# A change to a kernel

A Trainium2 kernel in raw Bass. Each change is traced through the code before it is run; then its result is given, and at the end why.

## The inputs

From the reference program:

~~~python
kernel_name = 'mk_decoder_preln_d2_seqx_r8_4beb38'
~~~

The reference program's inputs, by name, type and shape:

~~~text
x: float32 [4, 256, 256]
ctx_512: float32 [4, 1601, 64]
L0_attn_Wk: float32 [256, 256]
L0_attn_Wv: float32 [256, 256]
L0_attn_Wr: float32 [256, 256]
L0_attn_Wo: float32 [256, 256]
L0_attn_time_decay: float32 [16, 16]
L0_attn_time_first: float32 [16, 16]
L0_xattn_Wq: float32 [2048, 256]
L0_xattn_w_kc_q: float32 [16, 128, 192]
L0_xattn_w_kc_kv: float32 [16, 128, 64]
L0_xattn_W_qr: float32 [16, 192, 64]
L0_xattn_W_kr: float32 [16, 64, 64]
L0_xattn_Wo: float32 [256, 2048]
L0_ffn_gate_weight: float32 [8, 256]
L0_ffn_w1: float32 [8, 256, 256]
L0_ffn_w2: float32 [8, 256, 256]
L1_attn_w_qkv: float32 [3072, 256]
L1_attn_w_o: float32 [256, 2048]
L1_attn_qn_g: float32 [128]
L1_attn_qn_b: float32 [128]
L1_attn_kn_g: float32 [128]
L1_attn_kn_b: float32 [128]
L1_xattn_Wq: float32 [256, 256]
L1_xattn_Wkv_expand: float32 [512, 64]
L1_xattn_Wout: float32 [256, 256]
L1_ffn_router_w: float32 [16, 256]
L1_ffn_router_bias: float32 [16]
L1_ffn_Wu: float32 [16, 256, 128]
L1_ffn_Wg: float32 [16, 256, 128]
L1_ffn_Wd: float32 [16, 128, 256]
L1_ffn_Su: float32 [1, 256, 256]
L1_ffn_Sg: float32 [1, 256, 256]
L1_ffn_Sd: float32 [1, 256, 256]
~~~

## The kernel

This version passes the check below. Parts that the changes do not touch are left out, as marked.

~~~python
from contextlib import ExitStack
import numpy as np
import concourse.bass as bass
from concourse import mybir
P = 128
F32 = mybir.dt.float32
F32R = mybir.dt.float32r
BF16 = mybir.dt.bfloat16
ALU = mybir.AluOpType
ACT = mybir.ActivationFunctionType
AX = mybir.AxisListType.X
LN_EPS = 1e-5
B, T, C = 4, 256, 256
NT = B * T // P
KC = C // P
HALF = 512
L = 1601
LT = (L + P - 1) // P
LREST = L - (LT - 1) * P
D = 64
H = 16
PAIRS = H // 2
# ... lines 23 to 28 left out
class PsumBanks:
# ... lines 30 to 32 left out
        self.taken = {e: 0 for e in emptied}
# ... lines 34 to 47 left out
    def emptied(self, key):
        _, by, n = self.jobs[key]
# ... lines 50 to 54 left out
def decoder(nc, x, ctx_512, L0_attn_Wk, L0_attn_Wv, L0_attn_Wr, L0_attn_Wo, L0_attn_time_decay, L0_attn_time_first,
# ... lines 56 to 60 left out
    with ExitStack() as ctx:
        base = [nc.sbuf_base]
        def sb(name, shape, dt=F32):
            return ctx.enter_context(nc.sbuf_tensor(name, shape, dt))
        def sem(name):
            return ctx.enter_context(nc.semaphore(name))
        X = sb("X", [P, NT, C])
        ident = sb("ident", [P, P])
# ... lines 69 to 71 left out
        ones = sb("ones", [P, P])
        pool_tick = sb("pool_tick", [P, 8])
        arena = nc.sbuf_base
        room = nc.sbuf_usable_end - arena
        def at(name, offset, shape, dt=F32):
            size = int(np.prod(shape[1:])) * 4
            assert offset + size <= room, (name, offset + size, room)
            return nc.alloc_sbuf_tensor_at(name, shape, dt, offset=arena + offset)
# ... lines 80 to 83 left out
        PS = ctx.enter_context(nc.psum_tensor("PS", [P, 8 * 512], F32))
# ... lines 85 to 96 left out
        KVR = at("KVR", 91168, [P, B, LT, D])
# ... lines 98 to 100 left out
        DUP = at("DUP", 192768, [P, LT, 2 * D])
# ... lines 102 to 111 left out
        WkrT = at("WkrT", 24576, [D, H * D])
        x_woT = at("x_woT", 28672, [P, H, C])
        W1 = at("W1", 65536, [P, KC, H * QW])
        W2 = at("W2", 112672, [P, PAIRS, 2, 256])
        cosq = at("cosq", 129056, [P, 3, HALF])
        sinq = at("sinq", 135200, [P, 3, HALF])
        zc = at("zc", 141344, [P, 2, 3, HALF])
        zs = at("zs", 153632, [P, 2, 3, HALF])
        qlo = [at("qlo0", 165920, [P, HALF], F32R), at("qlo1", 199424, [P, HALF], F32R)]
# ... lines 121 to 135 stand in the diff
        f_w2 = at("f_w2", 16384, [P, E0, KC, C])
        f_rev = at("f_rev", 36352, [P, NT, E1])
        f_tri = at("f_tri", 37376, [P, P])
        f_l = at("f_l", 38400, [P, NT, E1])
# ... lines 140 to 223 left out
        q_moved = [sem("query_low_parts_moved_even"), sem("query_low_parts_moved_odd")]
# ... lines 225 to 245 left out
        phase_ended = sem("phase_ended")
# ... lines 247 to 260 left out
        wqr_shift = sem("wqr_shifted")
        q_high = sem("query_high_parts")
        dup_ready = sem("kv_duplicated")
# ... lines 264 to 280 stand in the diff
        comb_ready = sem("combine_ready")
        sq_ready = sem("squares_ready")
        m_part = sem("rotated_parts")
# ... lines 284 to 286 left out
        si_ready = sem("sums_inverted")
        sn_ready = sem("softmax_ready")
        mask_set = sem("causal_mask_ready")
# ... lines 290 to 307 stand in the diff
        def expert(w, e):
            return w[:, e, :] if len(w.shape) == 3 else w[:, e, :, :].rearrange("p k i -> p (k i)")
        A_UNITS = [(b, g, st) for b in range(B) for g in range(HKV) for st in range(2)]
# ... lines 311 to 313 left out
        def ended(eng, n):
            eng.drain().then_inc(phase_ended, 1)
            eng.wait_ge(phase_ended, 4 * (n + 1))
        @block.tensor
        def _(pe):
# ... lines 319 to 323 left out
            def mm(o, a, b, start=True, stop=True, **kw):
                return nc.tensor.matmul(o, a, b, start=start, stop=stop, **kw)
# ... lines 326 to 419 left out
            def q_job(n):
# ... lines 421 to 423 left out
                for c, r in enumerate((zc, zs)):
                    mm(ps[0:64, :], W2[:, p, c, 0:64], r[:, s, 0, :], c == 0, False, skip_group_check=True)
                    mm(ps[64:128, :], W2[:, p, c, 192:256], r[:, s, 2, :], c == 0, False, skip_group_check=True)
                for c, r in enumerate((zc, zs)):
                    last = mm(ps, W2[:, p, c, 64:192], r[:, s, 1, :], False, c == 1, skip_group_check=True)
                last.then_inc(filled, 1)
            wait_ht(1)
            z_jobs(0)
            for n in range(2 * PAIRS):
                if n + 1 < 2 * PAIRS:
# ... lines 434 to 512 stand in the diff
            turn_x(2)
            ended(pe, 4)
            pe.wait_ge(moe0_loaded, 16 * 5)
# ... lines 516 to 524 left out
            def rank0():
# ... lines 526 to 528 left out
                mm(ps[:, 0:NT * E0], ones[:, :], f_pre[:, :, 0:E0], False, True).then_inc(filled, 1)
            def up0(n, it):
                e, cols = n // 2, slice(n % 2 * HALF, (n % 2 + 1) * HALF)
# ... lines 532 to 696 left out
            def up1(key, by, i, n):
                e, cols = n // 2, slice(n % 2 * HALF, (n % 2 + 1) * HALF)
# ... lines 699 to 725 left out
        def _(act):
            steps = [0]
            def link(ins):
                steps[0] += 1
                ins.then_inc(act_step, 1)
                act.wait_ge(act_step, steps[0])
# ... lines 732 to 751 left out
            nc.scalar.activation(r_dec[:, :], r_dec[:, :], ACT.Exp, scale=-1.0).then_inc(decay_exp, 1)
            link(nc.scalar.activation(r_tf[:, :], r_tf[:, :], ACT.Exp))
            ht_out(0)
            for ct in range(KC):
                for half in range(2):
                    cols = slice(half * HALF, (half + 1) * HALF)
                    act.wait_ge(*banks.emptied(("kvr", 0, ct, half)))
                    nc.scalar.activation(r_w[:, ct, cols], r_w[:, ct, cols], ACT.Exp).then_inc(w_exp, 1)
            for ct in range(KC):
                for half in range(2):
                    cols = slice(half * HALF, (half + 1) * HALF)
                    ps = banks.take(("kvr", 2, ct, half), "act")
                    act.wait_ge(*banks.filled(("kvr", 2, ct, half)))
                    nc.scalar.activation(r_sig[:, ct, cols], ps, ACT.Sigmoid).then_inc(emptied["act"], 1)
# ... lines 766 to 770 left out
            for g in range(2):
                for kc in range(KC):
                    act.wait_ge(*banks.filled(("ht", 1, g, kc)))
                    nc.scalar.activation(z_HTh[:, g, kc, :], banks.bank(("ht", 1, g, kc)), ACT.Copy).then_inc(x_high1, 1)
# ... lines 775 to 778 left out
            nc.scalar.activation(*wqr_half(1), ACT.Copy).then_inc(wqr_shift, 1)
            for g in range(2):
                copy_out(("wkr", g), WkrT[:, g * HALF:(g + 1) * HALF], lambda ps: ps[0:D, :])
# ... lines 782 to 784 left out
            for n in range(2 * PAIRS):
                p, half = n // 2, n % 2
                act.wait_ge(*banks.filled(("q", p, half)))
                for s in range(2):
                    rows = slice(s * D, (s + 1) * D)
# ... lines 790 to 837 stand in the diff
            copy_out(("gT", 0), g_T[:, 0, :], lambda ps: ps[:, 0:E0])
            copy_out(("gT", 1), g_T[:, 1, :], lambda ps: ps[:, 0:E0])
            for half in range(2):
                for kc in range(KC):
                    cols = slice(half * HALF, (half + 1) * HALF)
                    nc.scalar.activation(f_HTh[:, kc, cols], HT[2][:, kc, cols], ACT.Copy).then_inc(x_high0, 1)
            def weights_high(e):
                if e >= 3:
                    act.wait_ge(*banks.filled(("d0", 2 * e - 5, 1)))
                for i, w in enumerate((f_w1, f_w2)):
                    nc.scalar.activation(f_wh[:, e % 3, i, :], expert(w, e), ACT.Copy).then_inc(w_high0, 1)
            def gelus(n):
# ... lines 850 to 857 left out
                nc.scalar.activation(f_hh[:, n % 3, :, :], f_h[:, n % 3, :, :], ACT.Copy).then_inc(h_high0, 1)
# ... lines 859 to 861 left out
            for n in range(2 * E0):
# ... lines 863 to 865 left out
                if n == 0:
                    act.wait_ge(e_shift, 1)
                    nc.scalar.activation(f_e[:, :, 0:E0], f_b[:, :, 0:E0], ACT.Exp).then_inc(e_exp, 1)
# ... lines 869 to 881 left out
            def scaled(n):
                act.wait_ge(hinv_ready, n + 1)
                act.wait_ge(m_sum, n + 1)
                for h in range(4):
                    m1 = a_m1[:, n % 6, h * P:(h + 1) * P]
                    ins = nc.scalar.activation(m1, m1, ACT.Copy, scale=a_ss[:, n % 4, h:h + 1])
# ... lines 888 to 905 left out
            def softmax_units(tag, units, base_n, scale):
                for k in range(len(units) + 3):
                    if k < len(units):
# ... lines 909 to 914 left out
                        for i in range(st + 1):
                            ps = banks.take((tag, "s", k, i), "act")
                            for j in range(per):
                                h = i * per + j
                                ins = nc.scalar.activation(s_sc[:, k % 4, h, 0:nk], ps[:, j * nk:(j + 1) * nk], ACT.Exp,
                                                           bias=s_nb[:, k % 3, h:h + 1], scale=scale,
                                                           accum_out=s_sm[:, k % 3, h:h + 1])
# ... lines 922 to 983 left out
        def _(dve):
            steps = [0]
            def link(ins):
                steps[0] += 1
                ins.then_inc(dve_step, 1)
                dve.wait_ge(dve_step, steps[0])
# ... lines 990 to 1016 left out
            def added(tag):
                def add(t):
# ... lines 1019 to 1038 left out
            for ct in range(KC):
                for half in range(2):
                    cols = slice(half * HALF, (half + 1) * HALF)
# ... lines 1042 to 1074 left out
            for p in range(PAIRS):
                ps = banks.take(("w2", p), "dve")
                dve.wait_ge(*banks.filled(("w2", p)))
                src = ps.rearrange("p (c w) -> p c w", c=2)
# ... lines 1079 to 1081 left out
                V.tensor_copy(W2[:, p, :, 192:256], src[:, :, 192:256]).then_inc(emptied["dve"], 1)
            ended(dve, 1)
            dve.wait_ge(rope_loaded, 32)
            def rotate(n):
                p, half, s = n // 2, n % 2, n % 2
                for j in range(3):
# ... lines 1088 to 1093 left out
                    V.tensor_tensor(zs[:, s, j, :], ps, sinq[:, j, :], ALU.mult).then_inc(emptied["dve"], 1)
            def lows(n):
# ... lines 1096 to 1098 left out
                if n >= 2:
                    dve.wait_ge(q_moved[s], 32 * (n // 2))
                for i in range(2):
                    rows = slice(i * D, (i + 1) * D)
                    hi = QALL[rows, p, 2 * half:2 * half + 2, i, :].bitcast(F32)
                    ins = V.tensor_tensor(qlo[s][rows, :].rearrange("p (b t) -> p b t", b=2),
                                          ps[rows, :].rearrange("p (b t) -> p b t", b=2), hi, ALU.subtract)
                ins.then_inc(emptied["dve"], 1)
            rotate(0)
            for n in range(2 * PAIRS):
                if n + 1 < 2 * PAIRS:
# ... lines 1110 to 1165 stand in the diff
            def bcast(a, n):
                return a.unsqueeze(2).to_broadcast([P, a.shape[1], n])
            def first_choice(src, E, dst, m):
                link(V.tensor_reduce(f_mx[:, m, :], src, AX, ALU.max))
                link(V.tensor_tensor(f_v[:, :, 0:E], src, bcast(f_mx[:, m, :], E), ALU.is_equal))
                link(V.tensor_tensor(f_v[:, :, 0:E], f_v[:, :, 0:E], f_rev[:, :, 0:E], ALU.mult))
                link(V.tensor_reduce(f_mx[:, 3, :], f_v[:, :, 0:E], AX, ALU.max))
                link(V.tensor_tensor(dst, f_v[:, :, 0:E], bcast(f_mx[:, 3, :], E), ALU.is_equal))
            for half in range(2):
                for kc in range(KC):
                    cols = slice(half * HALF, (half + 1) * HALF)
                    dve.wait_ge(x_high0, KC * half + kc + 1)
                    V.tensor_tensor(f_HTl[:, kc, cols], HT[2][:, kc, cols], f_HTh[:, kc, cols].bitcast(F32),
                                    ALU.subtract).then_inc(x_low0, 1)
            def weights_low(e):
                for i, (w, wl) in enumerate(((f_w1, f_w1l), (f_w2, f_w2l))):
                    dve.wait_ge(w_high0, 2 * e + i + 1)
                    V.tensor_tensor(expert(wl, e), expert(w, e), f_wh[:, e % 3, i, :].bitcast(F32),
                                    ALU.subtract).then_inc(w_low0, 1)
# ... lines 1185 to 1191 left out
            V.tensor_tensor(f_b[:, :, 0:E0], lg, bcast(f_mx[:, 0, :], E0), ALU.subtract).then_inc(e_shift, 1)
            link(V.memset(f_pre[:, 0, :], 0.0))
            for t in range(1, NT):
                dve.wait_ge(mask_ready, t - 1) if t > 1 else None
                V.tensor_tensor(f_pre[:, t, 0:E0], f_pre[:, t - 1, 0:E0], f_oh[:, t - 1, 0:E0], ALU.add).then_inc(mask_ready, 1)
# ... lines 1197 to 1205 left out
            def weigh(key, n, e):
# ... lines 1207 to 1210 left out
                for tt in range(2):
                    t = 4 * (n % 2) + 2 * key[2] + tt
                    ins = V.scalar_tensor_tensor(X[:, t, :], ps[:, tt * C:(tt + 1) * C], f_comb[:, t, e:e + 1], X[:, t, :],
# ... lines 1214 to 1246 left out
            def parts(n):
# ... lines 1248 to 1252 left out
                src, m1, m2 = ps.rearrange("p (h d) -> p h d", h=4), m1_of(n), a_m2[:, n % 2, :].rearrange("p (h d) -> p h d", h=4)
# ... lines 1254 to 1275 left out
            def softmax_units(tag, units, base_n, scale, after):
                for k in range(len(units) + 4):
                    if k < len(units):
                        st = units[k][-1]
                        per = 4 // (st + 1)
                        for i in range(st + 1):
                            key = (tag, "s", k, i)
                            dve.wait_ge(*banks.filled(key))
                            ins = V.tensor_reduce(s_mx[:, k % 3, i * per:(i + 1) * per],
# ... lines 1285 to 1310 left out
            for half in range(2):
                for kc in range(KC):
                    cols = slice(half * HALF, (half + 1) * HALF)
# ... lines 1314 to 1349 left out
        def _(pool):
            G = nc.gpsimd
            steps = [0]
            def link(ins):
                steps[0] += 1
                ins.then_inc(pool_step, 1)
                pool.wait_ge(pool_step, steps[0])
            link(G.memset(r_ones[:, :], 1.0))
            G.memset(ones[:, :], 1.0).then_inc(ones_set, 1)
            G.memset(KVR[:, :, LT - 1, :], 0.0).then_inc(kv_cleared, 1)
# ... lines 1360 to 1366 left out
            pool.drain().then_inc(kv_roped, 1)
            ended(pool, 0)
            G.memset(W2[:, :, :, :], 0.0).then_inc(w2_cleared, 1)
            def split(p):
                w = W1[:, :, 3 * P * p:3 * P * (p + 1)]
                link(G.tensor_copy(z_w[p][0][:, :, :], w))
                G.tensor_tensor(z_w[p][1][:, :, :], w, z_w[p][0][:, :, :].bitcast(F32), ALU.subtract).then_inc(w1_split, 1)
# ... lines 1374 to 1376 left out
            def doubled(b):
                for s in range(2):
                    G.tensor_copy(DUP[:, :, s * D:(s + 1) * D], KVR[:, b, :, :]).then_inc(dup_ready, 1)
            doubled(0)
            for p in range(2, PAIRS):
                if p == PAIRS - 1:
                    pool.wait_ge(*banks.filled(("z", 0, 1, 2)))
                split(p)
# ... lines 1385 to 1419 stand in the diff
                pool.wait_ge(gqa_bcast, 16 * 6)
                gain, bias = a_gb[:, 2 * i, :], a_gb[:, 2 * i + 1, :]
                link(G.tensor_tensor(a_gc[:, i, s, :], a_cos[:, s, :], gain, ALU.mult))
                link(G.tensor_tensor(a_gs[:, i, s, 0:64], a_sin[:, s, 0:64], gain[:, 64:128], ALU.mult))
                link(G.tensor_tensor(a_gs[:, i, s, 64:128], a_sin[:, s, 64:128], gain[:, 0:64], ALU.mult))
                link(G.tensor_tensor(a_bt[:, i, s, :], a_cos[:, s, :], bias, ALU.mult))
                link(G.tensor_tensor(a_tmp[:, s, 0:64], a_sin[:, s, 0:64], bias[:, 64:128], ALU.mult))
                link(G.tensor_tensor(a_tmp[:, s, 64:128], a_sin[:, s, 64:128], bias[:, 0:64], ALU.mult))
                link(G.tensor_tensor(a_bt[:, i, s, :], a_bt[:, i, s, :], a_tmp[:, s, :], ALU.add))
                pool.drain().then_inc(tables_ready, 1)
            for n in range(2 * E0):
# ... lines 1431 to 1433 left out
                G.tensor_tensor(f_hl[:, n % 3, :, :], f_h[:, n % 3, :, :], f_hh[:, n % 3, :, :].bitcast(F32),
                                ALU.subtract).then_inc(h_low0, 1)
            ended(pool, 5)
            def rotated(n):
                pool.wait_ge(m_part, n + 1)
                G.tensor_tensor(a_m1[:, n % 6, :], a_m1[:, n % 6, :], a_m2[:, n % 2, :], ALU.add).then_inc(m_sum, 1)
            def biased(n):
# ... lines 1441 to 1443 left out
                G.tensor_tensor(m1, m1, a_bt[:, i, s, :].unsqueeze(1).to_broadcast([P, 4, P]), ALU.add).then_inc(qk_ready, 1)
# ... lines 1445 to 1450 left out
            G.memset(y_v[:, :, :, :, :], 0.0).then_inc(v_cleared, 1)
            def over_sums(n, unit, base_n):
                nk = P * (unit[-1] + 1)
                pool.wait_ge(si_ready, base_n + n + 1)
                for h in range(4):
                    ins = G.tensor_scalar(s_sc[:, n % 4, h, 0:nk], s_sc[:, n % 4, h, 0:nk], s_ri[:, n % 4, h:h + 1], 1.0,
# ... lines 1457 to 1461 left out
            def masked_keys(k, heads=range(8)):
                ct, b = k // B, k % B
                for h in heads:
                    ins = G.tensor_scalar(y_km[:, b, ct, h, :], y_kr[:, ct, b * T:(b + 1) * T], y_hm[:, h:h + 1], 1.0,
# ... lines 1466 to 1485 left out
            for n in range(2 * E1X):
# ... lines 1487 to 1489 left out
                G.tensor_tensor(m_hl[:, n % 3, :], m_h[:, n % 3, :], m_hh[:, n % 3, :].bitcast(F32), ALU.subtract).then_inc(h_low, 1)
            ended(pool, 9)
        @block.sync
        def _(sp):
            xv = x.rearrange("b (t p) c -> (b t) p c", p=P)
            ov = out.rearrange("b (t p) c -> (b t) p c", p=P)
            sp.dma_start(ident[:, :], ident_c).then_inc(consts_loaded, 16)
# ... lines 1497 to 1505 left out
            for b in range(B):
                whole = (LT - 1) * P
                sp.dma_start(KVR[:, b, 0:LT - 1, :], ctx_512[b, 0:whole, :].rearrange("(t p) d -> p t d", p=P)).then_inc(kv_loaded, 16)
                sp.dma_start(KVR[0:LREST, b, LT - 1, :], ctx_512[b, whole:L, :]).then_inc(kv_loaded, 16)
# ... lines 1510 to 1519 left out
            for n in range(2 * PAIRS):
                p, half, s = n // 2, n % 2, n % 2
                sp.wait_ge(*banks.emptied(("q", p, half)))
                for i in range(2):
# ... lines 1524 to 1529 stand in the diff
            sp.dma_start(f_tri[:, :], tri_c).then_inc(moe0_loaded, 16)
            sp.dma_start(f_w1[:, :, :, :], L0_ffn_w1.rearrange("e (k p) i -> p e k i", p=P)).then_inc(moe0_loaded, 16)
            sp.dma_start(f_w2[:, :, :, :], L0_ffn_w2.rearrange("e (k p) i -> p e k i", p=P)).then_inc(moe0_loaded, 16)
            sp.dma_start(a_nat[:, :, :], L1_attn_w_qkv.rearrange("(o p) c -> p o c", p=P)).then_inc(gqa_loaded, 16)
            sp.dma_start(a_wo[:, :, :], L1_attn_w_o.rearrange("(o p) k -> p o k", p=P)).then_inc(gqa_loaded, 16)
            sp.wait_ge(phase_ended, 4 * 5)
            sp.dma_start(a_cos[:, :, :], cos1_c).then_inc(gqa_bcast, 16)
            sp.dma_start(a_sin[:, :, :], sin1_c).then_inc(gqa_bcast, 16)
            for i, a in enumerate((L1_attn_qn_g, L1_attn_qn_b, L1_attn_kn_g, L1_attn_kn_b)):
                sp.dma_start(a_gb[:, i, :], a.partition_broadcast(P)).then_inc(gqa_bcast, 16)
            sp.wait_ge(phase_ended, 4 * 6)
# ... lines 1541 to 1545 left out
            for b in range(B):
                sp.dma_start(y_lat[:, 2 * b:2 * b + 2, :], ctx_512[b, 0:T, :].rearrange("(t p) d -> p t d", p=P)).then_inc(lat_loaded, 16)
# ... lines 1548 to 1561 left out
            sp.wait_ge(phase_ended, 4 * 10)
# ... lines 1563 to 1565 left out
def shape_constants():
# ... lines 1567 to 1573 left out
    half = QW // 2
# ... lines 1575 to 1580 left out
    rows = lambda t: t.reshape(LT, P, D).transpose(1, 0, 2)
# ... lines 1582 to 1586 left out
    rows = lambda t: np.concatenate([t, t], -1).reshape(2, P, P).transpose(1, 0, 2)
# ... lines 1588 to 1600 left out
def kernel(**inputs):
# ... lines 1602 to 1608 left out
    for name in _INS + _CONSTS:
        a = _np.ascontiguousarray(inputs[name] if name in inputs else consts[name])
        arrays[f"in_{name}_dram"] = a
        args.append(nc.dram_tensor(f"in_{name}_dram", a.shape, _mybir.dt.from_np(a.dtype), kind="ExternalInput").ap())
    for i, (shape, dtype) in enumerate(_OUTS):
        dt = _mybir.dt.from_np(_np.dtype(dtype))
        args.append(nc.dram_tensor(f"out_{i}_dram", shape, dt, kind="ExternalOutput").ap())
# ... lines 1616 to 1619 left out
~~~

## The check

Each version is built for the chip and then run in the instruction-level simulator with its race detector on. The run must end, and the outputs must be finite and agree with the reference within bounds. A version can fail by a data race, a semaphore race, a deadlock, NaN or inf, wrong values, a read of memory that it has not written, or a refusal by the build. The simulator fills memory that was never written with NaN and refuses most reads of bytes that still belong to an earlier tile.

## Change 1, to the kernel above

~~~diff
--- before.py
+++ after.py
@@ -121,15 +121,16 @@
         QALL = at("QALL", 0, [P, PAIRS, B, 2, T], F32R)
         z_w = [[at(f"z_w{p}{i}", 8192 * (p or PAIRS - 1) + 3072 * i, [P, KC, 3 * P], F32R) for i in range(2)] for p in range(PAIRS)]
         z_HTh, z_HTl = at("z_HTh", 176384, [P, 2, KC, HALF], F32R), at("z_HTl", 168192, [P, 2, KC, HALF], F32R)
-        KH = [at("KH0", 65536, [P, L + 1], F32R), at("KH1", 80576, [P, L + 1], F32R)]
-        KL = [at("KL0", 71968, [P, L + 1], F32R), at("KL1", 104480, [P, L + 1], F32R)]
-        SC = [[at(f"S{s}{h}", 112672 + 6432 * (2 * s + h), [P, L]) for h in range(2)] for s in range(2)]
-        PT = at("PT", 138432, [P, 2, LT, P])
+        KH = [at("KH0", 65536, [P, L + 1], F32R), at("KH1", 78400, [P, L + 1], F32R)]
+        KL = [at("KL0", 71968, [P, L + 1], F32R), at("KL1", 145152, [P, L + 1], F32R)]
+        PW = [at(f"PW{c}", 104480 + 4096 * c, [P, 2 * HALF]) for c in range(6)] + [at("PW6", 133152, [P, HALF])]
+        ACC = at("ACC", 129056, [P, 2 * HALF])
+        LATE = at("LATE", 124960, [P, 4, HALF])
+        QM = [at(f"QM{i}", 135200 + 2048 * i, [P, HALF], F32R) for i in range(2)]
+        WS = [at(f"WS{i}", 139296 + 2048 * i, [P, HALF]) for i in range(2)]
+        pm = [at(f"pm{i}", 143392 + 128 * i, [P, 2, 2, 4]) for i in range(2)]
+        nm = [at(f"nm{i}", 143456 + 32 * i, [P, 4]) for i in range(2)]
         CTX = at("CTX", 151744, [P, PAIRS, B * T])
-        QC = [at(f"QC{s}", 78400 + 1024 * s, [P, 2, P], F32R) for s in range(2)]
-        mx = at("mx", 80448, [P, 2, 2, 2])
-        sm = at("sm", 80512, [P, 2, 2])
-        ri = at("ri", 80544, [P, 2, 2])
         g_nat = at("g_nat", 34816, [E0, C])
         g_T = at("g_T", 35840, [P, KC, E0])
         f_w1 = at("f_w1", 0, [P, E0, KC, C])
@@ -264,17 +265,21 @@
         kt_full = sem("keys_turned")
         kh_ready = sem("key_high_parts")
         kl_ready = sem("key_low_parts")
-        qc_ready = sem("query_tile_ready")
-        sc_full = sem("scores_filled")
-        sc_out = sem("scores_emptied")
-        p_exp = sem("probs_exponentiated")
-        p_rec = sem("prob_sums_inverted")
-        p_norm = sem("probs_normalised")
-        t_full = sem("turned_filled")
-        t_act = sem("turned_emptied_by_act")
-        t_dve = sem("turned_emptied_by_dve")
-        av_full = sem("context_filled")
-        av_out = sem("context_emptied")
+        rows_set = sem("key_pads_set")
+        qh_moved = [sem(f"query_high_rows_moved_{i}") for i in range(2)]
+        nat_full = sem("plain_scores_filled")
+        nat_read = sem("plain_scores_reduced")
+        mx_ready = sem("query_maxima_ready")
+        mt_full = sem("query_maxima_turned")
+        qm_ready = sem("maximum_rows_ready")
+        st_full = sem("turned_scores_filled")
+        p_ready = sem("weights_exponentiated")
+        ctx_part = sem("context_chunks_added")
+        ctx_read = sem("context_moved_out")
+        acc_step = sem("weights_added_by_pool")
+        sum_ready = sem("weight_sums_by_key_ready")
+        sum_full = sem("weight_sums_filled")
+        norm_done = sem("context_normalised")
         mask_ready = sem("expert_choice_ready")
         e_shift = sem("logits_shifted")
         e_exp = sem("logits_exponentiated")
@@ -290,18 +295,28 @@
         tables_ready = sem("head_rotation_tables_ready")
         m_scaled = sem("rotated_scaled")
         hinv_ready = sem("head_deviations_inverted")
-        TURNED_BY_ACT, TURNED_BY_DVE = (0, 1, 2, 4, 5, 6), (3, 7)
-        def turn_bank(r):
-            return PS[:, (4 + r % 3) * 512:(5 + r % 3) * 512]
-        def turned_out(tile_n, r):
-            by, taken = (t_act, TURNED_BY_ACT) if r in TURNED_BY_ACT else (t_dve, TURNED_BY_DVE)
-            return by, len(taken) * tile_n + taken.index(r) + 1
-        def before(b, v, k):
-            if not isinstance(v, int) or v >= k:
-                return b, v - k
-            return (b - 1, v - k + 2 * PAIRS) if b > 0 else None
-        def turned_part(r):
-            return (P, 4 * (r % 4), 4) if r % 4 < 3 else (LREST, 12, 1)
+        UNITS = B * PAIRS
+        CHUNKS = 7
+        G_ALL = UNITS * CHUNKS
+        LEAD = 9
+        ADDS = 4
+        SLOTS = range(-LEAD, G_ALL + 13)
+        MISC = PS[:, 7 * 512:8 * 512]
+        CTX_BANK = PS[:, 6 * 512:7 * 512]
+        def due(g, after):
+            u, r = divmod(g - after, CHUNKS)
+            return u if r == 0 and 0 <= u < UNITS else None
+        def keys_due(g):
+            u, c = divmod(g, CHUNKS)
+            b, q = divmod(u - 2, PAIRS)
+            return (b + 1, q) if c == 1 and 0 <= q < 4 and 0 <= b < B - 1 else None
+        def key_bank(b, q):
+            n = 7 if b else (7, 4, 5, 6)[q]
+            return PS[:, n * 512:(n + 1) * 512]
+        def plain_bank(n):
+            return (4, 0, 2)[n % 3] if n < CHUNKS else 4
+        def context_at(g):
+            return [k for k in (g - 2, g - 1) if g % 2 and 0 <= k < G_ALL]
         def wqr_half(s):
             swapped, plain = (w[:, :].rearrange("r (h s i) -> r h s i", h=H, s=2) for w in (WqrS, WqrT))
             return swapped[:, :, s, :], plain[:, :, 1 - s, :]
@@ -434,79 +449,96 @@
                     z_jobs(n + 1)
                 q_job(n)
             ended(pe, 2)
-            def keys(b):
+            misc_users = []
+            def misc_taken(sem_read, value):
+                if misc_users:
+                    pe.wait_ge(*misc_users[-1])
+                misc_users.append((sem_read, value))
+            def keys(b, q):
                 pe.wait_ge(dup_ready, 2 * (b + 1))
-                for g in range(4):
-                    if b > 0 and g < 3:
-                        pe.wait_ge(*turned_out(16 * b - 3, (6, 7, 5)[g]))
-                    if g == 3:
-                        pe.wait_ge(kl_ready, 4 * b + 1)
-                    for i, lt in enumerate(range(4 * g, min(4 * g + 4, LT))):
-                        w = P if lt < LT - 1 else LREST
-                        last = nc.tensor.transpose(turn_bank(g)[:, i * P:i * P + w], DUP[0:w, lt, :], ident[0:w, 0:w])
-                    last.then_inc(kt_full, 1)
-            def scores(b, v, st, hd):
-                pe.wait_ge(qc_ready, 16 * b + v + 1)
-                n = 2 * (16 * b + v) + hd
-                for half, chunks in enumerate((((0, 512), (512, 1024)), ((1024, 1536), (1536, L + 1)))):
-                    if not isinstance(n, int) or n > 0:
-                        pe.wait_ge(sc_out, 2 * n - 1 + half)
-                    for a, z in chunks:
-                        mm(PS[:, a:z], QC[st][:, hd, :], KH[b % 2][:, a:z], True, False)
-                        last = mm(PS[:, a:z], QC[st][:, hd, :], KL[b % 2][:, a:z], False, True)
-                    last.then_inc(sc_full, 1)
-            def turns(b, v, st, hd):
-                pe.wait_ge(p_norm, 2 * (16 * b + v) + hd + 1)
-                for i in range(4):
-                    r = 4 * hd + i
-                    if r >= 3:
-                        pe.wait_ge(*turned_out(16 * b + v, r - 3))
-                    elif isinstance(v, int) and v == 14 and b + 1 < B:
-                        pe.wait_ge(kl_ready, 4 * (b + 1) + (4, 2, 3)[r])
-                    elif not isinstance(v, int) or 16 * b + v > 0:
-                        pe.wait_ge(*turned_out(16 * b + v - 1, (6, 7, 5)[r]))
-                    ps = turn_bank(r)
-                    for c, lt in enumerate(range(4 * i, min(4 * i + 4, LT))):
-                        w = P if lt < LT - 1 else LREST
-                        last = nc.tensor.transpose(ps[0:w, c * P:(c + 1) * P], SC[st][hd][:, lt * P:lt * P + w], ident[:, :])
-                    last.then_inc(t_full, 1)
-            def context(b, v, st):
-                pe.wait_ge(t_act, len(TURNED_BY_ACT) * (16 * b + v + 1))
-                pe.wait_ge(t_dve, len(TURNED_BY_DVE) * (16 * b + v + 1))
-                if not isinstance(v, int) or 16 * b + v > 0:
-                    pe.wait_ge(av_out, 16 * b + v)
-                for lt in range(LT):
+                misc_taken(kl_ready, 4 * b + q + 1) if b or q == 0 else None
+                ps = key_bank(b, q)
+                for i, lt in enumerate(range(4 * q, min(4 * q + 4, LT))):
                     w = P if lt < LT - 1 else LREST
-                    for hd in range(2):
-                        last = mm(PS[hd * D:(hd + 1) * D, 3584 + st * P:3584 + (st + 1) * P],
-                                  KVR[0:w, b, lt, :], PT[0:w, hd, lt, :], lt == 0, lt == LT - 1)
-                last.then_inc(av_full, 1)
-            def tile(b, v, st):
-                last, used = before(b, v, 1), before(b, v, 2)
-                scores(b, v, st, 0)
-                if used:
-                    context(*used, st)
-                if last:
-                    turns(*last, 1 - st, 0)
-                scores(b, v, st, 1)
-                if last:
-                    turns(*last, 1 - st, 1)
-            keys(0)
-            for b in range(B):
-                pe.wait_ge(kl_ready, 4 * (b + 1))
-                tile(b, 0, 0)
-                tile(b, 1, 1)
-                with pe.Fori(1, PAIRS - 1) as j:
-                    tile(b, 2 * j, 0)
-                    tile(b, 2 * j + 1, 1)
-                tile(b, 14, 0)
-                if b + 1 < B:
-                    keys(b + 1)
-                tile(b, 15, 1)
-            context(B - 1, 14, 0)
-            for hd in range(2):
-                turns(B - 1, 15, 1, hd)
-            context(B - 1, 15, 1)
+                    last = nc.tensor.transpose(ps[:, i * P:i * P + w], DUP[0:w, lt, :], ident[0:w, 0:w])
+                last.then_inc(kt_full, 1)
+            def plain_scores(n):
+                u, i = divmod(n, CHUNKS)
+                b, p = divmod(u, PAIRS)
+                if n == 0:
+                    pe.wait_ge(rows_set, 1)
+                    for s in range(2):
+                        pe.wait_ge(q_moved[s], 32 * PAIRS)
+                if n >= CHUNKS:
+                    pe.wait_ge(nat_read, n)
+                elif n >= 3:
+                    pe.wait_ge(nat_read, n - 2)
+                if i == 0 and p == 0:
+                    pe.wait_ge(kl_ready, 4 * (b + 1))
+                for h in range(2):
+                    ps = PS[:, (plain_bank(n) + h) * 512:(plain_bank(n) + h + 1) * 512]
+                    for st in range(2) if i == 6 else (i // 3,):
+                        a, z = (0, HALF) if i < 6 else (st * P, st * P + 66)
+                        k0 = 3 * HALF if i == 6 else i % 3 * HALF
+                        last = mm(ps[:, a:z], QALL[h * D:(h + 1) * D, p, b, h, st * P:(st + 1) * P],
+                                  KH[b % 2][h * D:(h + 1) * D, k0:k0 + z - a])
+                last.then_inc(nat_full, 1)
+            def turn_maxima(u):
+                pe.wait_ge(mx_ready, u + 1)
+                misc_taken(qm_ready, u + 1)
+                nc.tensor.transpose(MISC[0:4, 0:P], nm[u % 2][:, :], ident[:, :]).then_inc(mt_full, 1)
+            def turned_scores(g):
+                u, c = divmod(g, CHUNKS)
+                b, p = divmod(u, PAIRS)
+                if c == 0:
+                    pe.wait_ge(qh_moved[u % 2], 32 * (u // 2 + 1))
+                    pe.wait_ge(qm_ready, u + 1)
+                if g >= 2:
+                    pe.wait_ge(p_ready, g - 1)
+                for j in range(2 if c < 6 else 1):
+                    lt = 2 * c + j
+                    w = P if c < 6 else LREST + 1
+                    n = 2 * (g % 2) + j
+                    ps = PS[0:w, n * 512:(n + 1) * 512]
+                    mm(ps, KH[b % 2][:, lt * P:lt * P + w], QALL[:, p, b, :, :], True, False)
+                    last = mm(ps, KL[b % 2][0:68, lt * P:lt * P + w], QM[u % 2][0:68, :], False, True)
+                last.then_inc(st_full, 1)
+            def context(g):
+                u, c = divmod(g, CHUNKS)
+                b = u // PAIRS
+                pe.wait_ge(p_ready, g + 1)
+                if c == 0 and u > 0:
+                    pe.wait_ge(ctx_read, u)
+                for j in range(2 if c < 6 else 1):
+                    lt = 2 * c + j
+                    w = P if c < 6 else LREST
+                    for h in range(2):
+                        last = mm(CTX_BANK[h * D:(h + 1) * D, 0:T], KVR[0:w, b, lt, :],
+                                  PW[c][0:w, j * HALF + h * T:j * HALF + (h + 1) * T], lt == 0, lt == LT - 1)
+                last.then_inc(ctx_part, 1)
+            def weight_sums(u):
+                pe.wait_ge(sum_ready, u + 1)
+                misc_taken(norm_done, u + 1)
+                for h in range(2):
+                    mm(MISC[h * D:(h + 1) * D, 0:T], ones[:, 0:D], WS[u % 2][:, h * T:(h + 1) * T], True, False)
+                for h in range(2):
+                    last = mm(MISC[h * D:(h + 1) * D, 0:T], ones[0:LREST, 0:D], PW[6][0:LREST, h * T:(h + 1) * T], False, True)
+                last.then_inc(sum_full, 1)
+            for q in range(4):
+                keys(0, q)
+            for g in SLOTS:
+                if due(g, -1) is not None:
+                    turn_maxima(due(g, -1))
+                if 0 <= g < G_ALL:
+                    turned_scores(g)
+                if 0 <= g + LEAD < G_ALL:
+                    plain_scores(g + LEAD)
+                for k in context_at(g):
+                    context(k)
+                if keys_due(g):
+                    keys(*keys_due(g))
+                if due(g, 11) is not None:
+                    weight_sums(due(g, 11))
             ended(pe, 3)
             for t in range(NT):
                 out_product(("xo", t), [(CTX[:, p, t * P:(t + 1) * P], U[:, p, :]) for p in range(PAIRS)])
@@ -790,48 +822,38 @@
                     src = banks.bank(("q", p, half))[rows, :].rearrange("p (b t) -> p b t", b=2)
                     nc.scalar.activation(QALL[rows, p, 2 * half:2 * half + 2, s, :], src, ACT.Copy).then_inc(q_high, 1)
             ended(act, 2)
-            def keys(b):
-                for g in range(4):
-                    act.wait_ge(kt_full, 4 * b + g + 1)
-                    w = min(HALF, L - g * HALF)
-                    nc.scalar.activation(KH[b % 2][:, g * HALF:g * HALF + w], turn_bank(g)[:, 0:w], ACT.Copy).then_inc(kh_ready, 1)
-            def exps(b, v, st, hd):
-                act.wait_ge(sc_out, 2 * (2 * (16 * b + v) + hd + 1))
-                nc.scalar.activation(SC[st][hd][:, :], SC[st][hd][:, :], ACT.Exp, bias=mx[:, st, hd, 1:2], scale=-1.0,
-                                     accum_out=sm[:, st, hd:hd + 1]).then_inc(p_exp, 1)
-            def turned(b, v, groups):
-                for r in groups:
-                    act.wait_ge(t_full, 8 * (16 * b + v) + r + 1)
-                    if r == 0 and (not isinstance(v, int) or 16 * b + v > 0):
-                        act.wait_ge(av_full, 16 * b + v)
-                    rows, lt, n = turned_part(r)
-                    nc.scalar.activation(PT[0:rows, r // 4, lt:lt + n, :], turn_bank(r)[0:rows, 0:n * P], ACT.Copy).then_inc(t_act, 1)
-            def context(b, j, v, st):
-                act.wait_ge(av_full, 16 * b + v + 1)
-                nc.scalar.activation(CTX[:, j, (2 * b + st) * P:(2 * b + st + 1) * P],
-                                     PS[:, 3584 + st * P:3584 + (st + 1) * P], ACT.Copy).then_inc(av_out, 1)
-            def tile(b, v, st, used_j):
-                last, used = before(b, v, 1), before(b, v, 2)
-                exps(b, v, st, 0)
-                if used:
-                    context(used[0], used_j, used[1], st)
-                if last:
-                    turned(*last, TURNED_BY_ACT)
-                exps(b, v, st, 1)
-            keys(0)
-            for b in range(B):
-                tile(b, 0, 0, PAIRS - 1)
-                tile(b, 1, 1, PAIRS - 1)
-                with act.Fori(1, PAIRS - 1) as j:
-                    tile(b, 2 * j, 0, bass.ds(j - 1, 1))
-                    tile(b, 2 * j + 1, 1, bass.ds(j - 1, 1))
-                tile(b, 14, 0, PAIRS - 2)
-                if b + 1 < B:
-                    keys(b + 1)
-                tile(b, 15, 1, PAIRS - 2)
-            context(B - 1, PAIRS - 1, 14, 0)
-            turned(B - 1, 15, TURNED_BY_ACT)
-            context(B - 1, PAIRS - 1, 15, 1)
+            def keys(b, q):
+                act.wait_ge(kt_full, 4 * b + q + 1)
+                w = min(HALF, L - q * HALF)
+                nc.scalar.activation(KH[b % 2][:, q * HALF:q * HALF + w], key_bank(b, q)[:, 0:w], ACT.Copy).then_inc(kh_ready, 1)
+            def weights(g):
+                u, c = divmod(g, CHUNKS)
+                act.wait_ge(st_full, g + 1)
+                if u > 0:
+                    act.wait_ge(ctx_part, g - CHUNKS + 1)
+                    if c <= ADDS:
+                        act.wait_ge(acc_step, ADDS * (u - 1) + max(c, 1))
+                    elif c == 5:
+                        act.wait_ge(sum_ready, u)
+                    else:
+                        act.wait_ge(sum_full, u)
+                n = 2 * (g % 2)
+                rows, w = (P, 2 * HALF) if c < 6 else (LREST, HALF)
+                nc.scalar.activation(PW[c][0:rows, :], PS[0:rows, n * 512:n * 512 + w], ACT.Exp).then_inc(p_ready, 1)
+            def context_out(u):
+                b, p = divmod(u, PAIRS)
+                act.wait_ge(ctx_part, CHUNKS * (u + 1))
+                nc.scalar.activation(CTX[:, p, b * T:(b + 1) * T], CTX_BANK[:, 0:T], ACT.Copy).then_inc(ctx_read, 1)
+            for q in range(4):
+                keys(0, q)
+            for g in SLOTS:
+                if 0 <= g < G_ALL:
+                    weights(g)
+                for k in context_at(g):
+                    if k % CHUNKS == CHUNKS - 1:
+                        context_out(k // CHUNKS)
+                if keys_due(g):
+                    keys(*keys_due(g))
             ended(act, 3)
             turned_norm(2)
             ended(act, 4)
@@ -1110,56 +1132,62 @@
                     rotate(n + 1)
                 lows(n)
             ended(dve, 2)
-            def keys(b):
-                for g in range(4):
-                    dve.wait_ge(kh_ready, 4 * b + g + 1)
-                    w = min(HALF, L - g * HALF)
-                    cols = slice(g * HALF, g * HALF + w)
-                    V.tensor_tensor(KL[b % 2][:, cols], turn_bank(g)[:, 0:w], KH[b % 2][:, cols].bitcast(F32), ALU.subtract).then_inc(kl_ready, 1)
-            def scores_out(b, v, st, hd):
-                n = 2 * (16 * b + v) + hd
-                for half, (a, z) in enumerate(((0, 1024), (1024, L))):
-                    dve.wait_ge(sc_full, 2 * n + half + 1)
-                    if half == 0 and (not isinstance(v, int) or 16 * b + v >= 2):
-                        dve.wait_ge(t_full, 8 * (16 * b + v - 2) + 4 * hd + 4)
-                    if half == 1:
-                        dve.wait_ge(sc_out, 2 * n + 1)
-                    V.tensor_scalar(SC[st][hd][:, a:z], PS[:, a:z], -1.0, mx[:, st, hd, 0:1] if half else None,
-                                    ALU.mult, ALU.min, accum_out=mx[:, st, hd, half:half + 1]).then_inc(sc_out, 1)
-            def invert(b, v, st, hd):
-                dve.wait_ge(p_exp, 2 * (16 * b + v) + hd + 1)
-                V.reciprocal(ri[:, st, hd:hd + 1], sm[:, st, hd:hd + 1]).then_inc(p_rec, 1)
-            def turned(b, v, groups):
-                for r in groups:
-                    dve.wait_ge(t_full, 8 * (16 * b + v) + r + 1)
-                    if r == TURNED_BY_DVE[0] and (not isinstance(v, int) or 16 * b + v > 0):
-                        dve.wait_ge(av_full, 16 * b + v)
-                    rows, lt, n = turned_part(r)
-                    V.tensor_copy(PT[0:rows, r // 4, lt:lt + n, :], turn_bank(r)[0:rows, 0:n * P]).then_inc(t_dve, 1)
-            def tile(b, v, st):
-                last = before(b, v, 1)
-                scores_out(b, v, st, 0)
-                if last:
-                    invert(*last, 1 - st, 1)
-                invert(b, v, st, 0)
-                if last:
-                    turned(*last, TURNED_BY_DVE[:1])
-                scores_out(b, v, st, 1)
-                if last:
-                    turned(*last, TURNED_BY_DVE[1:])
-            keys(0)
-            for b in range(B):
-                tile(b, 0, 0)
-                tile(b, 1, 1)
-                with dve.Fori(1, PAIRS - 1) as j:
-                    tile(b, 2 * j, 0)
-                    tile(b, 2 * j + 1, 1)
-                tile(b, 14, 0)
-                if b + 1 < B:
-                    keys(b + 1)
-                tile(b, 15, 1)
-            invert(B - 1, 15, 1, 1)
-            turned(B - 1, 15, TURNED_BY_DVE)
+            def keys(b, q):
+                dve.wait_ge(kh_ready, 4 * b + q + 1)
+                w = min(HALF, L - q * HALF)
+                cols = slice(q * HALF, q * HALF + w)
+                V.tensor_tensor(KL[b % 2][0:D, cols], key_bank(b, q)[0:D, 0:w], KH[b % 2][0:D, cols].bitcast(F32),
+                                ALU.subtract).then_inc(kl_ready, 1)
+            def maxima(n):
+                u, i = divmod(n, CHUNKS)
+                dve.wait_ge(nat_full, n + 1)
+                if i == 0 and u >= 2:
+                    dve.wait_ge(mx_ready, u - 1)
+                k = plain_bank(n)
+                src = PS[:, k * 512:(k + 2) * 512].rearrange("p (h c) -> p h c", h=2)
+                if i < 6:
+                    ins = V.tensor_reduce(pm[u % 2][:, :, i // 3, i % 3], src, AX, ALU.max)
+                else:
+                    src = src[:, :, 0:2 * P].rearrange("p h (s c) -> p h s c", s=2)[:, :, :, 0:LREST]
+                    ins = V.tensor_reduce(pm[u % 2][:, :, :, 3], src, AX, ALU.max)
+                ins.then_inc(nat_read, 1)
+                if i == 6:
+                    dve.wait_ge(nat_read, n + 1)
+                    V.tensor_reduce(nm[u % 2][:, :].rearrange("p (h s) -> p h s", h=2), pm[u % 2][:, :, :, :], AX, ALU.max,
+                                    negate=True).then_inc(mx_ready, 1)
+            def maximum_rows(u):
+                dve.wait_ge(mt_full, u + 1)
+                if u >= 2:
+                    dve.wait_ge(st_full, CHUNKS * (u - 1))
+                V.tensor_tensor(QM[u % 2][64:68, :].rearrange("p (j t) -> p j t", j=4),
+                                MISC[0:4, 0:P].unsqueeze(1).to_broadcast([4, 4, P]),
+                                ident[0:4, 0:4].unsqueeze(2).to_broadcast([4, 4, P]), ALU.mult).then_inc(qm_ready, 1)
+            def key_sums(u):
+                dve.wait_ge(acc_step, ADDS * (u + 1))
+                dve.wait_ge(p_ready, CHUNKS * u + 6)
+                if u >= 2:
+                    dve.wait_ge(sum_full, u - 1)
+                V.tensor_reduce(WS[u % 2][:, :], LATE[:, :, :].rearrange("p k c -> p c k"), AX, ALU.add).then_inc(sum_ready, 1)
+            def normalised(u):
+                b, p = divmod(u, PAIRS)
+                dve.wait_ge(sum_full, u + 1)
+                link(V.reciprocal(MISC[:, 0:T], MISC[:, 0:T]))
+                dve.wait_ge(ctx_read, u + 1)
+                out_ = CTX[:, p, b * T:(b + 1) * T]
+                V.tensor_tensor(out_, out_, MISC[:, 0:T], ALU.mult).then_inc(norm_done, 1)
+            for q in range(4):
+                keys(0, q)
+            for g in SLOTS:
+                if due(g, -1) is not None:
+                    maximum_rows(due(g, -1))
+                if due(g, 12) is not None:
+                    normalised(due(g, 12))
+                if 0 <= g + LEAD < G_ALL:
+                    maxima(g + LEAD)
+                if keys_due(g):
+                    keys(*keys_due(g))
+                if due(g, 9) is not None:
+                    key_sums(due(g, 9))
             ended(dve, 3)
             turned_norm(2, added("xo"))
             ended(dve, 4)
@@ -1385,35 +1413,23 @@
             ended(pool, 2)
             for k in (*KH, *KL):
                 link(G.memset(k[:, L:L + 1].bitcast(F32), 0.0))
-            def query(b, j, v, st):
-                if not isinstance(v, int) or 16 * b + v >= 2:
-                    pool.wait_ge(sc_full, 4 * (16 * b + v - 1))
-                G.tensor_copy(QC[st][:, :, :], QALL[:, j, b, :, st * P:(st + 1) * P]).then_inc(qc_ready, 1)
-            def norm(b, v, st, hd):
-                pool.wait_ge(p_rec, 2 * (16 * b + v) + hd + 1)
-                G.tensor_tensor(pool_tick[:, 2 * st + hd:2 * st + hd + 1], ones[:, 0:1], ones[:, 0:1], ALU.mult)
-                G.tensor_scalar(SC[st][hd][:, :], SC[st][hd][:, :], ri[:, st, hd:hd + 1], 1.0,
-                                ALU.mult, ALU.mult).then_inc(p_norm, 1)
-            def tile(b, j, v, st):
-                norm(b, v, st, 0)
-                if not isinstance(v, int):
-                    query(b, j, v + 2, st)
-                elif b + 1 < B:
-                    query(b + 1, 0, v - 14, st)
-                norm(b, v, st, 1)
-            pool.wait_ge(q_moved[0], 32 * PAIRS)
-            pool.wait_ge(q_moved[1], 32 * PAIRS)
-            query(0, 0, 0, 0)
-            query(0, 0, 1, 1)
-            for b in range(B):
-                if b + 1 < B:
+            for k in KL:
+                link(G.memset(k[64:68, :].bitcast(F32), 1.0))
+            pool.drain().then_inc(rows_set, 1)
+            def added_up(u):
+                for i in range(ADDS):
+                    pool.wait_ge(p_ready, CHUNKS * u + i + 2)
+                    if i == 0 and u > 0:
+                        pool.wait_ge(sum_ready, u)
+                    if i > 0:
+                        pool.wait_ge(acc_step, ADDS * u + i)
+                    G.tensor_tensor(ACC[:, :], PW[0][:, :] if i == 0 else ACC[:, :], PW[i + 1][:, :], ALU.add).then_inc(acc_step, 1)
+            for u in range(UNITS):
+                b, p = divmod(u, PAIRS)
+                if p == 1 and b + 1 < B:
                     pool.wait_ge(kt_full, 4 * (b + 1))
                     doubled(b + 1)
-                with pool.Fori(0, PAIRS - 1) as j:
-                    tile(b, bass.ds(j + 1, 1), 2 * j, 0)
-                    tile(b, bass.ds(j + 1, 1), 2 * j + 1, 1)
-                tile(b, None, 14, 0)
-                tile(b, None, 15, 1)
+                added_up(u)
             ended(pool, 3)
             ended(pool, 4)
             def head_tables(i, s):
@@ -1524,6 +1540,16 @@
                     o = slice((1 - i) * D, (2 - i) * D)
                     sp.dma_start(QALL[o, p, 2 * half:2 * half + 2, i, :].bitcast(F32),
                                  qlo[s][i * D:(i + 1) * D, :].bitcast(F32).rearrange("p (b t) -> p b t", b=2)).then_inc(q_moved[s], 16)
+            for s in range(2):
+                sp.wait_ge(q_moved[s], 32 * PAIRS)
+            sp.wait_ge(phase_ended, 4 * 3)
+            for u in range(UNITS):
+                b, p = divmod(u, PAIRS)
+                if u >= 2:
+                    sp.wait_ge(st_full, CHUNKS * (u - 1))
+                for h in range(2):
+                    sp.dma_start(QM[u % 2][0:D, h * T:(h + 1) * T].bitcast(F32),
+                                 QALL[h * D:(h + 1) * D, p, b, h, :].bitcast(F32)).then_inc(qh_moved[u % 2], 16)
             sp.wait_ge(phase_ended, 4 * 4)
             sp.dma_start(g_nat[:, :], L0_ffn_gate_weight).then_inc(moe0_loaded, 16)
             sp.dma_start(f_rev[:, :, :], rev_c).then_inc(moe0_loaded, 16)
~~~

### Trace

1. Hunks in order.
- Layout: KH1 to 78400, KL1 to 145152; new PW0..6, ACC, LATE, QM, WS, pm, nm; SC, PT, QC, mx, sm, ri go.
- Semaphores: eleven removed, fifteen added.
- Helpers: UNITS=32, CHUNKS=7, G_ALL=224, LEAD=9, MISC = bank 7, CTX_BANK = bank 6.
- PE: keys, plain_scores, turn_maxima, turned_scores, context, weight_sums.
- ACT: keys, weights, context_out.
- DVE: keys (rows 0:64 of KL only), maxima, maximum_rows, key_sums, normalised.
- Pool: memset of KL rows 64:68, `rows_set`, added_up.
- SP: DMAs into QM rows 0:64.

2. Byte ranges. KH/KL rows are 1602×4 = 6408 bytes. KH0 65536..71944, KL0 71968..78376, KH1 78400..84808, KL1 145152..151560, below CTX at 151744. PW0..PW5 span 104480..129056, ACC 129056..133152, PW6 133152..135200, QM 135200..139296, WS 139296..143392. LATE is 124960..133152, exactly PW5 plus ACC. KVR from 91168 is 4×13×64×4 = 13312 bytes and ends at 104480, touching PW0 without overlap.

3. pm and nm. pm is [P,2,2,4] = 64 bytes: pm0 143392..143456, pm1 143520..143584. nm is 16 bytes: nm0 143456..143472, nm1 143488..143504. All four are disjoint. The nm offsets are multiples of 32 like the old `ri` at 80544.

4. Who writes LATE before `key_sums` reads it? No printed line writes under the name LATE. ACT writes `PW[5]` in `weights` (c=5, 128 rows, 1024 columns) and Pool writes `ACC[:, :]`. The read waits on `acc_step` ≥ 4(u+1) and `p_ready` ≥ 7u+6, so the bytes are complete and the sum covers PW0..4 (in ACC) plus PW5, with PW6 added in weight_sums. The arithmetic holds. But these bytes were last written as PW5 and ACC, and the simulator refuses most reads of bytes that still belong to an earlier tile. `V.tensor_reduce(WS.., LATE[:, :, :].rearrange(...))` at slot g=9 reads bytes never written as LATE: a refused read, on every schedule, if the run gets there.

5. Does something fail earlier? Pool after phase 2: memsets of column L for the four key tensors, then `k[64:68, :]` of KL to 1.0, all linked, then drain and `rows_set`. Against ACT's write of KH0 columns 0:1601 and DVE's write of KL0 rows 0:64, columns below 1601: disjoint from column 1601 and rows 64:68. PE waits `rows_set` at n=0, before any read of either.

6. keys(0,q): banks 7,4,5,6. q=0 takes MISC with entry (kl_ready,1). Widths 512,512,512,65; q=3 transposes lt=12 with w=65. ACT copies after `kt_full`, DVE subtracts after `kh_ready`, so ACT and DVE never share a bank at once. DVE has one PSUM input, legal. plain_scores(0) waits `kl_ready` ≥ 4 before writing banks 4,5. Bank 6 is first written by context(0), later in PE order after that wait.

7. plain_scores, g=-9 onward. n=0..6 use banks 4,0,2,4,0,2,4 (plus one). n=3 waits nat_read ≥ 1 (n=0 read), n=6 waits ≥ 4 (n=3 read), n=7 waits ≥ 7. Each reuse is covered. The two h matmuls come from row tiles 0 and 64 and go to different banks, as the Trainium skill page "PSUM — Partial Sum Buffer" demands. For i=6, both st write columns st·128..st·128+66 with start set; data stays, nothing accumulates; keys 1536..1602 include the zeroed pad column; DVE reads only 0:65. Operands share their start partition h·64.

8. turned_scores(0) writes banks 0,1, and g=1 banks 2,3, which held n=4 and n=5. At g=-2 PE waited nat_read ≥ 7 for n=7, so they were read. turn_maxima(0) at g=-1 waits mx_ready ≥ 1, raised in maxima(6) at g=-3 on DVE. No cycle: PE at g=-1 does turn_maxima, DVE at g=-1 maximum_rows, then maxima(8).

9. maximum_rows writes `QM[64:68]` from `MISC[0:4]` and `ident[0:4, 0:4]`. One PSUM input, one SBUF input, so the rule on two SBUF inputs in different quadrants does not apply. Whether the builder accepts inputs at partition 0 with output at 64 for 4 partitions: the Trainium skill does not say. The product gives row j the value −max on block j, j = 2h+s, matching the (h, t) column order of QM and the `(h s)` order of nm. KL rows 64:68 are ones, so −max is added to each column. `negate=True` is likewise a builder matter not printed.

10. QM rows 0:64 come from two SP DMAs per unit, 32 per unit on `qh_moved[u%2]`; PE waits 32(u//2+1). The next DMAs on that semaphore wait st_full ≥ 7(u−1), after PE passed the earlier wait, so counts cannot mix. SP waits `phase_ended` ≥ 12 first, freeing the old cosq/sinq bytes. QM is written under its own name in rows 0:68, which is all that is read. QALL columns for h hold high and low parts in the two row halves; KH duplicated gives kh·(qh+ql), and KL·QM adds kl·qh.

11. weights(g): banks 2(g%2).., refilled at g+2 after `p_ready` ≥ g+1. For c=6 rows 0:65, 512 columns, written by a matmul with w=66. PW reuse at u=1: c=0 waits ctx_part ≥ 1 and acc_step ≥ 1; c=2 waits acc_step ≥ 2 (PW2 is read at i=1, count 2); c=5 waits sum_ready ≥ 1; c=6 waits sum_full ≥ 1. For c=5, g=12, sum_ready comes from g=9; for c=6, g=13, sum_full from PE g=11. PE context(13) at g=15 follows, so no cycle.

12. context: odd g runs k=g−2, g−1; g=1 gives k=0, g=3 gives 1,2; g=225 gives 223. The h=0 and h=1 groups sit in quadrants 0–1 and 2–3 of bank 6, independent zero regions. context(7) at g=9 waits ctx_read ≥ 1; ACT issues context_out(0) at g=7 after ctx_part ≥ 7 from PE g=7. Closed by those waits.

13. Pool added_up(0): waits p_ready ≥ 2..5 and acc_step chain; ACC is written at i=0 before its read. key_sums(0) then executes at DVE slot g=9 after maxima(18), which needs PE plain_scores(18) at g=9, needing nat_read ≥ 18 from g=8. Reachable.

14. Remaining places. MISC chain: turn_maxima(1) at g=6, weight_sums(0) at g=11 waits qm_ready ≥ 2, turn_maxima(2) at g=13 waits norm_done ≥ 1 from DVE g=12; keys(1,0) at g=15 waits qm_ready ≥ 3. KH[1] rewrite for b=3 at u=18.. follows ACT's `st_full` waits beyond unit 15. doubled(b+1) waits kt_full ≥ 4(b+1), reached at u=8(b−1)+5, before p=1 of b. These chains close.

15. Weighing. No race or cycle appears before slot 9. A builder refusal of the partition-shifted write or of `negate` is possible but unshown. The certain fault is the read of LATE, whose bytes were last written as PW5 and ACC; the forecast is a refused read at key_sums(0).

Verdict before the run: it reads memory that it has not written, or goes out of bounds (chance of passing: 22 in 100).

### Result

The version read memory that it had not written, or went out of bounds.

~~~text
RuntimeError: Attempt to read data for sbuf tensor LATE_122 (id: 86) accessed memory that's potentially conflicting with
  - PW5_119 (line 79, 
~~~

## Trying a fix

Step 4 found this. The message, cut after `PW5_119 (line 79,`, names `LATE_122` as the reader and `PW5` as the owner. The repair has to give all 8192 bytes from 124960 one owner, so `PW[5]` and `ACC` become slices of `LATE`.

~~~diff
--- before.py
+++ after.py
@@ -124,7 +124,7 @@
         KH = [at("KH0", 65536, [P, L + 1], F32R), at("KH1", 78400, [P, L + 1], F32R)]
         KL = [at("KL0", 71968, [P, L + 1], F32R), at("KL1", 145152, [P, L + 1], F32R)]
-        PW = [at(f"PW{c}", 104480 + 4096 * c, [P, 2 * HALF]) for c in range(6)] + [at("PW6", 133152, [P, HALF])]
-        ACC = at("ACC", 129056, [P, 2 * HALF])
-        LATE = at("LATE", 124960, [P, 4, HALF])
+        LATE = at("LATE", 124960, [P, 4 * HALF])
+        PW = [at(f"PW{c}", 104480 + 4096 * c, [P, 2 * HALF]) for c in range(5)] + [LATE[:, 0:2 * HALF], at("PW6", 133152, [P, HALF])]
+        ACC = LATE[:, 2 * HALF:4 * HALF]
         QM = [at(f"QM{i}", 135200 + 2048 * i, [P, HALF], F32R) for i in range(2)]
         WS = [at(f"WS{i}", 139296 + 2048 * i, [P, HALF]) for i in range(2)]
@@ -1168,5 +1168,5 @@
                 if u >= 2:
                     dve.wait_ge(sum_full, u - 1)
-                V.tensor_reduce(WS[u % 2][:, :], LATE[:, :, :].rearrange("p k c -> p c k"), AX, ALU.add).then_inc(sum_ready, 1)
+                V.tensor_reduce(WS[u % 2][:, :], LATE[:, :].rearrange("p (k c) -> p c k", k=4), AX, ALU.add).then_inc(sum_ready, 1)
             def normalised(u):
                 b, p = divmod(u, PAIRS)
~~~

Exp, the Pool adds and the reduction now address one tensor, at the same bytes and in the same order. The waits on `acc_step`, `p_ready` and `sum_ready` still order writes against reads, and no space is added. The new risk is small: indexing a slice again, and splitting and permuting in one `rearrange`. The larger risk is a fault after slot 9, in the `MISC` users, the second batch's keys or the values, which this run never reached. Chance of passing: 77 in 100.

The patched version passed the check.

The patched version passed, so reads through slices of `LATE` are accepted and the later slots and values hold in the simulator; it was not run on a chip. Bytes, waits and instructions are the same as before, so the patch only quiets the check: it gives the bytes the owner the check asks for. It gives up no overlap and no part of the change, and no other printed place shows this slip. One owner was not the only possible repair: by the same rule, reading `PW[5]` and `ACC` each under its own name would also do.

## Why change 1 failed

The rule is the checker's and is stated in the check: most reads of bytes that still belong to an earlier tile are refused, whatever order the semaphores give. Before the change no printed phase 3 line read one tensor's bytes under another's name. By the code only the checker objects: `acc_step` ≥ 4(u+1) and `p_ready` ≥ 7u+6 already order the read after both writers. The failing version was not run on a chip.

The trace in hindsight. Step 4 decided it, and step 13 showed that the read is reached. Step 14 is false for b=0 in "reached at u=8(b−1)+5": `keys_due` gives that unit for b ≥ 1 only. For b=0 `kt_full` reaches 4 in the opening `keys(0, q)` loop, and the chain still closes.

Step 6 is false in "Bank 6 is first written by context(0)": `key_bank(0, 3)` is bank 6, so `keys(0, 3)` writes it first. context(0) is the next writer and still comes after the wait on `kl_ready` ≥ 4. Step 1's "fifteen added" counts names: `qh_moved` is a list of two, so sixteen semaphores are added.

The first run had already passed the build, which settles step 9's doubts for this build: the write to `QM[u % 2][64:68, :]` from partitions 0:4 and `negate=True` were accepted. Step 10's account of the halves of `QALL` rested partly on left-out lines. The pass of the patched version bears out that no second fault was hidden behind the refused read.

To carry over. When a layout change adds an SBUF tensor at a fixed offset over other tensors to read them as one range, check that every byte it reads was last written under that tensor's own name or through a slice of it. If the last writer used another tensor's name, the simulator refuses most such reads, this `tensor_reduce` among them, however well the semaphores order them.
